# A change to a kernel

A Trainium2 kernel in raw Bass. Each change is traced through the code before it is run; then its result is given, and at the end why.

## The inputs

The reference program's inputs, by name, type and shape:

~~~text
x: float32 [4, 512, 512]
fside_BxS2xS2_0: float32 [4, 512, 512]
ctx_1024: float32 [4, 512, 256]
L0_attn_q_weight: float32 [512, 512]
L0_attn_k_weight: float32 [512, 512]
L0_attn_v_weight: float32 [512, 512]
L0_attn_o_weight: float32 [512, 512]
L0_attn_q_bias: float32 [512]
L0_attn_k_bias: float32 [512]
L0_attn_v_bias: float32 [512]
L0_attn_o_bias: float32 [512]
L0_ffn_router_w: float32 [8, 512]
L0_ffn_w1: float32 [2048, 512]
L0_ffn_b1: float32 [2048]
L0_ffn_w2: float32 [512, 2048]
L0_ffn_b2: float32 [512]
~~~

## The kernel

This version passes the check below. Parts that the changes do not touch are left out, as marked.

~~~python
from contextlib import ExitStack
import concourse.bass as bass
from concourse import mybir
F32, BF16, U32, I32 = mybir.dt.float32, mybir.dt.bfloat16, mybir.dt.uint32, mybir.dt.int32
ALU, ACT, AX = mybir.AluOpType, mybir.ActivationFunctionType, mybir.AxisListType
RMAX = bass.bass_isa.ReduceOp.max
RABS = bass.bass_isa.ReduceOp.absmax
P = 128
B, S, D = 4, 512, 512
T = B * S
NT = T // P
CT = D // P
HEADS, DH = 32, 16
CHUNK = 64
NC = T // CHUNK
GH = 4
NG = HEADS // GH
NI = B * NG
KB = S // P
QMAX = 7.0
ROUND = 12582912.0
LN_EPS = 1e-5
E, CAP, FF = 8, 128, 2048
# ... lines 24 to 29 left out
RING = 4
MROW = 96
Q_PARTS = (0, 0, 0, 1, 1, 2)
K_PARTS = (0, 1, 2, 0, 1, 0)
class Own:
    def __init__(self, eng, sem):
        self.eng, self.sem, self.n = eng, sem, 0
    def __call__(self, ins):
        self.n += 1
        ins.then_inc(self.sem, 1)
        self.eng.wait_ge(self.sem, self.n)
def decoder_kernel(nc, x, fside, ctxw, wq, wk, wv, wo, bq, bk, bv, bo, router, w1, b1, w2, b2, out, stop="all"):
    ctx = ExitStack()
    with ctx:
        def sb(name, shape, dt=F32):
            return ctx.enter_context(nc.sbuf_tensor(name, shape, dt))
        def sem(name):
            return ctx.enter_context(nc.semaphore(name))
        def dram(name, shape, dt=F32):
# ... lines 49 to 56 stand in the diff
        WR = slab[4][:, 0:4096].rearrange("p (r o d) -> p r o d", r=2, o=CT)
        WI = slab[4][:, 4096:6144].bitcast(BF16).rearrange("p (r o d) -> p r o d", r=2, o=CT)
# ... lines 59 to 69 stand in the diff
            a = slab[n][:, lo:lo + (width * 4 if dt == F32 else width * 2)]
            a = a if dt == F32 else a.bitcast(BF16)
# ... lines 72 to 75 left out
        def turned(lo, w):
            return slab[4][:, lo:lo + w * 2].bitcast(BF16).rearrange("p (i t) -> p i t", i=w // P)
        LXT, LWT = [turned(2048, w) for w in DIN], [turned(3072, w) for w in DIN]
        LH, LA, LSG = tiles(4, 4096, D), tiles(4, 6144, FFH), tiles(4, 7168, FFH)
        DIAG = slab[2][:, 0:1536].rearrange("p (a d) -> p a d", a=3)
        ROWW = slab[2][:, 1536:2048]
        LXM, LWM = slab[2][:, 2048:2560], slab[2][:, 2560:3072]
        WRAW1 = slab[2][:, :].rearrange("p (j d) -> p j d", d=D)
        WRAW2 = slab[2][:, :].rearrange("p (o f) -> p o f", o=CT)
        W1T = slab[3][:, :].rearrange("p (c f) -> p c f", c=CT)
        W2T = slab[4][:, :].rearrange("p (j o) -> p j o", o=D)
# ... lines 87 to 113 stand in the diff
        lsc, lin = sb("lsc", [P, 2, CT]), sb("lin", [P, 2, CT])
        wbf = WB[:, :, :, :].rearrange("p a b c -> p (a b c)").bitcast(F32)
        at = [0]
        def route(*shape, dt=F32):
            n = 1
            for d in shape:
# ... lines 120 to 129 left out
        RWT = route(CT, E)
# ... lines 131 to 147 left out
        assert at[0] <= 4096
        b1col = sb("b1col", [P, FT])
        b2row = WOT[:, 0]
        YR = WOT[:, 1:3]
        PS = ctx.enter_context(nc.psum_tensor("PS", [P, 8, 512], F32))
        WTRB = PS[:, 4:6, :].rearrange("p a b -> p (a b)").bitcast(BF16).rearrange("p (i o) -> p i o", i=CT)
# ... lines 154 to 165 stand in the diff
        dve_own, pool_own, act_own = sem("dve_own"), sem("pool_own"), sem("act_own")
        consts = sem("consts")
        wi_ready, wb_tr, wo_tr, wb_out, wo_out = (sem(n) for n in ("wi_ready", "wb_tr", "wo_tr", "wb_out", "wo_out"))
        ve_ready, rstd_ready, rows_ready, rows_tr, rows_out = (
            sem(n) for n in ("ve_ready", "rstd_ready", "rows_ready", "rows_tr", "rows_out"))
        tm_ready, tmax_ready, qs_ready, q_dve, q_pool = (
            sem(n) for n in ("tm_ready", "tmax_ready", "qs_ready", "q_dve", "q_pool"))
        dg_ready, swrow_ready, swrow_out, cb_ready, ab_ready, cbrow_ready, cvd_out, cbb_in = (
            sem(n) for n in ("dg_ready", "swrow_ready", "swrow_out", "cb_ready", "ab_ready", "cbrow_ready", "cvd_out",
                             "cbb_in"))
        qk_mm, qk_scaled, qk_added, qk_h, qk_r, qk_m, qk_l = (
            sem(n) for n in ("qk_mm", "qk_scaled", "qk_added", "qk_h", "qk_r", "qk_m", "qk_l"))
        split_out = sem("split_out")
        v_mm, v_scaled, v_added = sem("v_mm"), sem("v_scaled"), sem("v_added")
        at_ready = sem("at_ready")
        qk_in = [sem(f"qk_in{r}") for r in range(RING)]
        s_ready, s_free, ms_ready, mt_ready, mt_copied = (
            sem(n) for n in ("s_ready", "s_free", "ms_ready", "mt_ready", "mt_copied"))
        mrow_in = [sem("mrow_in0"), sem("mrow_in1")]
# ... lines 185 to 191 stand in the diff
        l_max, l_maxt, l_ratio, l_root, l_diag, l_row, l_xs, l_scale, l_scaled, l_q, l_qt, l_rowt, l_out = (
            sem("l_" + n) for n in ("max", "maxt", "ratio", "root", "diag", "row", "xs", "scale", "scaled", "q", "qt",
                                    "rowt", "out"))
        l_mm, l_h, l_silu = sem("l_mm"), sem("l_h"), sem("l_silu")
        x2_done, x2_out, w1_in, w2_in, b12_in, rw_in, meta_init = (
            sem(n) for n in ("x2_done", "x2_out", "w1_in", "w2_in", "b12_in", "rw_in", "meta_init"))
        wt_tr, wt_out, rwt_ready, logit_mm, lg_ready, lg_exp = (
            sem(n) for n in ("wt_tr", "wt_out", "rwt_ready", "logit_mm", "lg_ready", "lg_exp"))
        oh_ready, cum_ready, any_ready, rank_ready, dest_ready, meta_out, meta_in = (
            sem(n) for n in ("oh_ready", "cum_ready", "any_ready", "rank_ready", "dest_ready", "meta_out", "meta_in"))
        sid_ready, xg_in, xg_zero = sem("sid_ready"), sem("xg_in"), sem("xg_zero")
        f1_mm, gelu_out, f2_mm, y_ready, y_out = (sem(n) for n in ("f1_mm", "gelu_out", "f2_mm", "y_ready", "y_out"))
        dump = sem("dump")
        def steps(eng, body):
            for i in range(RING):
                body(i, i, True)
            with eng.Fori(1, NI // RING - 1) as n:
                for r in range(RING):
# ... lines 210 to 215 stand in the diff
        block = ctx.enter_context(nc.Block())
        @block.sync
        def _(sp):
# ... lines 219 to 223 left out
            for b in range(B):
                sp.dma_start(X[:, 4 * b:4 * b + 4], x[b].rearrange("(t p) d -> p t d", p=P)).then_inc(x_in[b], 16)
# ... lines 226 to 237 left out
            for u in range(2):
                sp.dma_start(CBB[64 * u:64 * u + 64],
                             CVD[0].rearrange("(t u) d -> u t d", u=2)[u:u + 1].broadcast_to([64, NT, D])).then_inc(cbb_in, 16)
            for k in range(8):
                m, o = k // 4, k % 4
                sp.wait_ge(qk_l, k + 1)
# ... lines 244 to 249 stand in the diff
                    for j, part in enumerate(parts):
                        src = QKS[m][part][bass.ds(i, 1)].rearrange("a (h j) q -> (a j) h q", h=GH)
                        sp.dma_start(dst[DH * j:DH * j + DH, r], src).then_inc(qk_in[r], 16)
# ... lines 253 to 293 stand in the diff
            sp.wait_ge(cvd_out, 32)
            for u in range(2):
                sp.dma_start(CBB[64 * u:64 * u + 64],
                             CVD[1].rearrange("(t u) d -> u t d", u=2)[u:u + 1].broadcast_to([64, NT, D])).then_inc(cbb_in, 16)
            sp.wait_ge(o_added, NT)
            for n in range(2 * B):
                if n >= 2:
                    sp.wait_ge(l_xs, n - 1)
                src = (fside, ctxw)[n % 2][n // 2]
                sp.dma_start(LW[n % 2], src.rearrange("(o p) d -> p o d", p=P)).then_inc(lw_in[n % 2], 16)
            sp.dma_start(RWRAW[0:E], router).then_inc(rw_in, 16)
            sp.dma_start(b1col[:, :], b1.rearrange("(j p) -> p j", p=P), allow_slow_non_contiguous=True).then_inc(b12_in, 16)
            sp.dma_start(b2row, b2.unsqueeze(0).broadcast_to([P, D])).then_inc(b12_in, 16)
            sp.wait_ge(l_h, 8 * B)
            sp.dma_start(WRAW1, w1.rearrange("(j p) d -> p j d", p=P)).then_inc(w1_in, 16)
            sp.wait_ge(x2_done, B)
            for b in range(B):
                sp.dma_start(out[b].rearrange("(t p) d -> p t d", p=P), X[:, 4 * b:4 * b + 4]).then_inc(x2_out, 16)
# ... lines 312 to 314 left out
            sp.dma_start(WRAW2, w2.rearrange("(o p) f -> p o f", p=P)).then_inc(w2_in, 16)
            sp.wait_ge(meta_out, 16 * NT)
# ... lines 317 to 325 stand in the diff
            own = Own(pool, pool_own)
            own(nc.gpsimd.memset(identf[:, :], 0.0))
            nc.gpsimd.affine_select(out=identf[:, :], in_=identf[:, :], compare_op=ALU.not_equal, fill=1.0, base=0,
                                    pattern=[[-1, P]], channel_multiplier=1).then_inc(consts, 1)
            own(nc.gpsimd.memset(half[:, :], -0.5))
            nc.gpsimd.memset(ones[:, :], 1.0).then_inc(consts, 1)
            nc.gpsimd.memset(rnd[:, :], ROUND).then_inc(consts, 1)
            def inv_std(k, n=NT):
                pool.wait_ge(ve_ready, k)
                nc.gpsimd.tensor_tensor(rstd[:, 0:n], ve[:, 0:n], half[:, 0:n], ALU.pow).then_inc(rstd_ready, 1)
            def quantise(k):
# ... lines 337 to 362 stand in the diff
                nc.gpsimd.tensor_tensor(V[:, t // KB, :, t % KB], HB[:, t % 4].rearrange("p (g c) -> p g c", g=NG),
                                        CBB[:, t].rearrange("p (g c) -> p g c", g=NG), ALU.add).then_inc(v_added, 1)
            pool.wait_ge(v_added, NT)
            own(nc.gpsimd.memset(VST[:, :, :, :, DH:32], 1.0))
            def body(i, r, more):
                wait(pool, pv_done, KB * (i - 1))
                src = slab[4][:, bass.ds(i * (KB * 64), KB * 64)].rearrange("p (k h j) -> p k h j", k=KB, h=GH)
                for k in range(KB):
# ... lines 371 to 376 stand in the diff
                pool.wait_ge(o_scaled, t + 1)
                nc.gpsimd.tensor_tensor(HB[:, t % 4], HB[:, t % 4], CBB[:, t], ALU.add).then_inc(o_added, 1)
            inv_std(2)
            own(nc.gpsimd.memset(ls[:, :], 0.5))
            for n in range(2 * B):
# ... lines 382 to 419 left out
        def _(dve):
# ... lines 421 to 441 left out
            def norm(k):
                if k == 1:
                    for b in range(B):
                        dve.wait_ge(x_in[b], 16)
                moments(X, NT, (1, 3)[k - 1])
                for t in range(NT):
                    if t >= 4:
                        dve.wait_ge(rows_tr, NT * (k - 1) + t - 3)
                    nc.vector.tensor_scalar(HB[:, t % 4], X[:, t], mv[:, t, 0:1], rstd[:, t:t + 1],
# ... lines 451 to 458 stand in the diff
                own(nc.vector.tensor_scalar(flat["cbias"], flat["sc"], 0.5, None, ALU.mult))
# ... lines 460 to 490 stand in the diff
                dve.wait_ge(q_dve, 3 * k)
            weight(0)
# ... lines 493 to 497 left out
            for n, (m, row) in enumerate(((2, SWV), (3, SWO))):
# ... lines 499 to 515 left out
            nc.vector.tensor_copy(SWO[:, :], PS[:, 4, :]).then_inc(ab_ready, 1)
            dve.wait_ge(ab_ready, 1)
            def rest(k):
                dve.wait_ge(qk_h, k + 1)
                nc.vector.tensor_tensor(XF[:, k % 2], XF[:, k % 2], SPLIT[:, k % 2, 0], ALU.subtract).then_inc(qk_r, 1)
            for k in range(8):
                m, o = k // 4, k % 4
                dve.wait_ge(qk_mm, k + 1)
                if k >= 2:
# ... lines 525 to 532 stand in the diff
            for t in range(NT):
                dve.wait_ge(v_mm, t + 1)
                if t >= 4:
                    dve.wait_ge(v_added, t - 3)
# ... lines 537 to 568 stand in the diff
            nc.vector.tensor_tensor(cbrow[:, :], PS[0:NC, 7, :], cbrow[:, :], ALU.add).then_inc(cbrow_ready, 1)
            def residual(t):
                dve.wait_ge(o_added, t + 1)
                nc.vector.tensor_tensor(X[:, t], X[:, t], HB[:, t % 4], ALU.add).then_inc(x1_done, 1)
            for t in range(NT):
# ... lines 574 to 576 left out
                nc.vector.scalar_tensor_tensor(HB[:, t % 4], PS[:, t % 4], s0col[:, t:t + 1], SWO[:, :],
                                               ALU.mult, ALU.mult).then_inc(o_scaled, 1)
# ... lines 579 to 662 left out
            def prefix(total, a, b, count):
                src, step = total, 1
                while step < count:
                    dst = a if src is not a else b
                    own(nc.vector.tensor_copy(dst[:, 0:step], src[:, 0:step]))
                    own(nc.vector.tensor_tensor(dst[:, step:count], src[:, step:count], src[:, 0:count - step], ALU.add))
                    src, step = dst, 2 * step
# ... lines 670 to 705 left out
        def _(pe):
# ... lines 707 to 737 left out
            for n in range(2):
                nc.tensor.matmul(PS[:, 3 + n, :], ones[:, :], HB[:, 2 * n], start=True, stop=True).then_inc(swrow_ready, 1)
            pe.wait_ge(qs_ready, 1)
            for m in range(2):
# ... lines 742 to 751 stand in the diff
            pe.wait_ge(ab_ready, 1)
            for k in range(8):
                m, o = k // 4, k % 4
                if k >= 2:
                    pe.wait_ge(qk_scaled, k - 1)
# ... lines 757 to 763 stand in the diff
                    pe.wait_ge(qk_scaled, 8)
# ... lines 765 to 789 stand in the diff
                    pe.wait_ge(vst_ready, i + 1)
                    wait(pe, cx_copied, i)
                for h in range(GH):
# ... lines 793 to 832 stand in the diff
            pe.wait_ge(probs, 8 * NI)
            for t in range(NT):
# ... lines 835 to 841 stand in the diff
            LPX = PS[:, 4:6].rearrange("p a b -> p (a b)").bitcast(BF16)
            LPW = PS[:, 6:8].rearrange("p a b -> p (a b)").bitcast(BF16)
            for n in range(2 * B):
# ... lines 845 to 847 left out
                for a, m in enumerate((LXM, LWM)):
# ... lines 849 to 870 left out
            pe.wait_ge(l_h, 8 * B)
            norm(2)
            pe.wait_ge(rw_in, 16)
            for i in range(CT):
                ins = nc.tensor.transpose(PS[:, 0, E * i:E * i + E], RWRAW[0:E, P * i:P * i + P], identf[0:E, 0:E])
            ins.then_inc(rwt_ready, 1)
            pe.wait_ge(rwt_ready, 2)
# ... lines 878 to 884 stand in the diff
            for j in range(FT):
                if j >= 2:
                    pe.wait_ge(wt_out, j - 1)
                for i in range(CT):
                    ins = nc.tensor.transpose(PS[:, 6 + j % 2, P * i:P * i + P], WRAW1[:, j, P * i:P * i + P], identf[:, :])
# ... lines 890 to 926 left out
        def _(act):
            def weight(m):
                act.wait_ge(wb_tr, m + 1)
                nc.scalar.activation(WB[:, m], WTRB, ACT.Copy).then_inc(wb_out, 1)
                act.wait_ge(wo_tr, m + 1)
                nc.scalar.activation(WT3[:, m] if m < 3 else WOT[:, :, :], PS[:, 0:4, :], ACT.Copy).then_inc(wo_out, 1)
            def norm(k, dst=HT, count=NT):
# ... lines 934 to 940 stand in the diff
            norm(1)
            weight(2)
            weight(3)
            def second(k):
                act.wait_ge(qk_r, k + 1)
                nc.scalar.activation(SPLIT[:, k % 2, 1], XF[:, k % 2], ACT.Copy).then_inc(qk_m, 1)
            act.wait_ge(q_dve, 3)
            act.wait_ge(q_pool, 1)
            for k in range(8):
                act.wait_ge(qk_added, k + 1)
                if k >= 2:
                    act.wait_ge(split_out, 48 * (k - 1))
                nc.scalar.activation(SPLIT[:, k % 2, 0], XF[:, k % 2], ACT.Copy).then_inc(qk_h, 1)
                if k:
# ... lines 955 to 973 stand in the diff
                    if pair == 0:
# ... lines 975 to 986 stand in the diff
                w = DIN[n % 2]
                act.wait_ge(l_scale, 2 * n + 1)
                for k, m in enumerate((LXS, LWS)):
# ... lines 990 to 1014 left out
            act.wait_ge(x2_out, 16 * B)
# ... lines 1016 to 1019 left out
                    nc.scalar.activation(HID[h][:, j], PS[:, n % 4], ACT.Gelu, bias=b1col[:, j:j + 1]).then_inc(gelu_out, 1)
_INS = ["x", "fside_BxS2xS2_0", "ctx_1024", "L0_attn_q_weight", "L0_attn_k_weight", "L0_attn_v_weight",
        "L0_attn_o_weight", "L0_attn_q_bias", "L0_attn_k_bias", "L0_attn_v_bias", "L0_attn_o_bias",
        "L0_ffn_router_w", "L0_ffn_w1", "L0_ffn_b1", "L0_ffn_w2", "L0_ffn_b2"]
STOP = "all"
def kernel(**inputs):
    import numpy as _np
    import concourse.bacc as _bacc
    from concourse import mybir as _mybir
    from concourse.bass_utils import run_bass_kernel_spmd as _run
# ... lines 1030 to 1039 left out
~~~

## The check

Each version is built for the chip and then run in the instruction-level simulator with its race detector on. The run must end, and the outputs must be finite and agree with the reference within bounds. A version can fail by a data race, a semaphore race, a deadlock, NaN or inf, wrong values, a read of memory that it has not written, or a refusal by the build. The simulator fills memory that was never written with NaN and refuses most reads of bytes that still belong to an earlier tile. The race detector takes semaphore waits and drains, with what follows from them, as order. Queue order serves between TensorE's matmuls and transposes, except in the row-tile case below; on another engine it does not order a compute instruction's write after an earlier compute instruction's read, whatever the distance. It also counts as data races, when nothing orders them, two engines on one PSUM bank and 32-partition quadrant, reads included; two matmuls from different row tiles of one tiling mode into one bank and quadrant; and two Pool instructions in which different Q7 cores both read or both write the same 16 partitions, the cores being counted from each operand's start partition. A wait on an engine's compute instruction covers its earlier compute instructions. Most reads of SBUF or PSUM bytes last written under another tensor's name are refused, padding included.

## Change 1, to the kernel above

~~~diff
--- before.py
+++ after.py
@@ -49,8 +49,9 @@
             return nc.dram_tensor(name, shape, dt, kind="Internal").ap()
         slab = [sb(f"slab{i}", [P, 8192]) for i in range(5)]
         X = slab[0][:, :].rearrange("p (t d) -> p t d", d=D)
-        HT = slab[1][:, :].rearrange("p (c t) -> p c t", c=CT)
-        QT = slab[2][:, 0:4096].bitcast(BF16).rearrange("p (c t) -> p c t", c=CT)
+        HT = slab[1][:, :].rearrange("p (b c t) -> p b c t", b=B, c=CT)
+        QT = slab[2][:, 0:4096].bitcast(BF16).rearrange("p (b c t) -> p b c t", b=B, c=CT)
+        QTF = slab[2][:, 0:4096].bitcast(BF16)
         XF = slab[2][:, 4096:8192].rearrange("p (r t) -> p r t", r=2)
         SPLIT = slab[1][:, 0:6144].bitcast(BF16).rearrange("p (r s t) -> p r s t", r=2, s=3)
         WT3 = slab[3][:, 0:6144].rearrange("p (m i o) -> p m i o", m=3, i=CT)
@@ -59,11 +60,10 @@
         WTMP = slab[4][:, 6144:8192].rearrange("p (o d) -> p o d", o=CT)
         V = slab[4][:, :].rearrange("p (b g k c) -> p b g k c", b=B, g=NG, k=KB)
         CBB = slab[3][:, :].rearrange("p (t d) -> p t d", d=D)
-        QP = slab[1][:, 0:4096].bitcast(BF16).rearrange("p (r h q) -> p r h q", r=RING, h=GH)
-        KP = slab[1][:, 4096:8192].bitcast(BF16).rearrange("p (r h q) -> p r h q", r=RING, h=GH)
+        QP = slab[2][:, 0:4096].bitcast(BF16).rearrange("p (r h q) -> p r h q", r=RING, h=GH)
+        KP = slab[2][:, 4096:8192].bitcast(BF16).rearrange("p (r h q) -> p r h q", r=RING, h=GH)
         PROB = slab[3][:, :].rearrange("p (k h q) -> p k h q", k=KB, h=GH)
-        CX4 = slab[1][:, :].rearrange("p (c b q) -> p c b q", c=CT, b=B)
-        RB4 = slab[2][:, :].rearrange("p (c b q) -> p c b q", c=CT, b=B)
+        CTX = slab[1][:, :].rearrange("p (g q) -> p g q", q=S)
         H2 = slab[1][:, :].rearrange("p (t d) -> p t d", d=D)
         DIN = (D, FFH)
         def tiles(n, lo, width, dt=F32):
@@ -87,27 +87,28 @@
         XG = slab[2][:, 0:4096].rearrange("p (t d) -> p t d", d=D)
         XGT = slab[2][:, 4096:8192].rearrange("p (c t) -> p c t", c=CT)
         HID = [slab[n][:, :].rearrange("p (j t) -> p j t", t=S) for n in range(2)]
+        SPREAD = slab[4][:, 0:DH * P]
         WB = sb("WB", [P, 4, CT, D], BF16)
         WOT = sb("WOT", [P, CT, D])
         HB = sb("HB", [P, 4, D])
         SWV, SWO = sb("SWV", [P, D]), sb("SWO", [P, D])
         identf, ones = sb("identf", [P, P]), sb("ones", [P, P])
         identb = sb("identb", [P, P], BF16)
-        CXS = slab[2][:, 0:1024].rearrange("p (r q) -> p r q", r=2)
-        VST = slab[2][:, 1024:2048].rearrange("p (r k h c) -> p r k h c", r=2, k=KB, h=GH)
+        CXS = HB[:, 0:2]
+        VST = HB[:, 2:4].rearrange("p r (k h c) -> p r k h c", k=KB, h=GH)
         stats = sb("stats", [P, NT, 6])
         mv = sb("mv", [P, NT, 2])
         ve, rstd, half = sb("ve", [P, NT]), sb("rstd", [P, NT]), sb("half", [P, NT])
         sw, swi, wamax = sb("sw", [P, 4, CT]), sb("swi", [P, 4, CT]), sb("wamax", [P, CT])
         bcol = sb("bcol", [P, 2, CT])
         cbrow = sb("cbrow", [NC, D])
-        small = {n: sb(n, [P, CT, NC]) for n in ("mx", "mn", "cbias", "cmax", "ind", "pw", "inv", "pws", "sc")}
+        small = {n: sb(n, [P, CT * NC]) for n in ("mx", "mn", "cbias", "cmax", "ind", "pw", "inv", "pws", "sc")}
         tm, tmaxb, s0, s0i = sb("tm", [P, NC]), sb("tmaxb", [P, NC]), sb("s0", [P, NC]), sb("s0i", [P, NC])
         s0col = sb("s0col", [P, NT])
         AQ, BQ = sb("AQ", [P, 2, CT, NC]), sb("BQ", [P, 2, CT, NC])
-        NM = sb("NM", [P, RING, 16])
-        MS = slab[2][:, 2176:2192].bitcast(BF16).rearrange("p (a s c) -> p a s c", a=2, s=2)
-        MT = slab[2][0:16, 2048:2176].bitcast(BF16).rearrange("p (a q) -> p a q", a=2)
+        NM = SWV[:, 144:144 + 16 * RING].rearrange("p (r n) -> p r n", r=RING)
+        MS = SWV[:, 128:144].bitcast(BF16).rearrange("p (a s c) -> p a s c", a=2, s=2)
+        MT = SWV[0:16, 0:128].bitcast(BF16).rearrange("p (a q) -> p a q", a=2)
         rnd = sb("rnd", [P, 1])
         lmax = sb("lmax", [P, 2, CT])
         lr, ls, lsi = sb("lr", [P, CT]), sb("ls", [P, CT]), sb("lsi", [P, CT])
@@ -154,12 +155,19 @@
         QKS = [dram(f"{n}_split", [3, NI, GH * DH, S], BF16) for n in "qk"]
         CVD = [dram(f"chunk_bias_rows{n}", [NC, D]) for n in range(2)]
         METAD = dram("slot_tokens", [SLOTS, 2])
-        CX = dram("ctx_raw", [NI, P, S])
-        RD = dram("inv_den", [P, S])
+        CBT = small["mn"][:, :].rearrange("p (c n) -> p c n", c=CT)
+        DEN = dram("denominators", [NI * GH, S])
+        BCN = B * CT * (S // CHUNK)
         def bc(ap):
-            return ap.unsqueeze(3).broadcast_to([P, ap.shape[1], NC, CHUNK])
+            return ap.unsqueeze(2).broadcast_to([P, ap.shape[1], CHUNK])
         def by_chunk(ap):
-            return ap.rearrange("p c (n k) -> p c n k", k=CHUNK)
+            return ap.rearrange("p (n k) -> p n k", k=CHUNK)
+        def over_channels(ap):
+            return ap[:, :].rearrange("p (b c n) -> p c b n", b=B, c=CT)
+        Q_DVE = 96
+        def quantised(lo, hi):
+            a = slab[1][:, CHUNK * lo:CHUNK * hi]
+            return a, by_chunk(a)
         x_in = [sem(f"x_in{b}") for b in range(B)]
         w_in = [sem(f"w_in{m}") for m in range(4)]
         b_in = sem("b_in")
@@ -185,7 +193,7 @@
         st_ready, probs, vst_ready, pv_done, cx_copied = (
             sem(n) for n in ("st_ready", "probs", "vst_ready", "pv_done", "cx_copied"))
         cx_out = [sem("cx_out0"), sem("cx_out1")]
-        den_in, rd_ready, rd_out, cx_in, rb_in = (sem(n) for n in ("den_in", "rd_ready", "rd_out", "cx_in", "rb_in"))
+        den_in, rd_ready, rb_mm = (sem(n) for n in ("den_in", "rd_ready", "rb_mm"))
         norm_done = sem("norm_done")
         bo_in, o_mm, o_scaled, o_added, x1_done = (sem(n) for n in ("bo_in", "o_mm", "o_scaled", "o_added", "x1_done"))
         lw_in = [sem("lw_in0"), sem("lw_in1")]
@@ -210,6 +218,21 @@
                     body(n * RING + r, r, True)
             for i in range(NI - RING, NI):
                 body(i, i % RING, i + 1 < NI)
+        ORDER = [(0, 0), (1, 0), (0, 1), (1, 1), (2, 0), (2, 1), (3, 0), (3, 1)]
+        DONE = {k: ORDER.index((k, 1)) for k in range(KB)}
+        LEAD = [[("S", 1 + (2 * s + 4 + e) // 16, (2 * s + 4 + e) % 16) for e in range(2)]
+                + [("M", 1, s // 4)] * (s % 4 == 3) for s in range(8)]
+        TURN = [item for part in LEAD for item in part]
+        SBANK = (0, 1, 7)
+        MTP = PS[0:16, SBANK[2], 0:64].bitcast(BF16)
+        assert all(n % 3 == 2 for n, item in enumerate(TURN) if item[0] == "M") and len(TURN) % 3 == 0
+        def exists(j):
+            return not isinstance(j, int) or 0 <= j < NI
+        def turns(i, lo=0, hi=len(TURN)):
+            for n in range(lo, hi):
+                kind, ahead, m = TURN[n]
+                if exists(i + ahead):
+                    yield kind, i + ahead, m, n
         def wait(eng, semaphore, value):
             if not isinstance(value, int) or value > 0:
                 eng.wait_ge(semaphore, value)
@@ -244,6 +267,7 @@
                 for s in range(3):
                     sp.dma_start(QKS[m][s].rearrange("(b g) r q -> (g r) b q", b=B)[P * o:P * o + P],
                                  SPLIT[:, k % 2, s].rearrange("p (b q) -> p b q", b=B)).then_inc(split_out, 16)
+            sp.wait_ge(v_mm, NT)
             sp.wait_ge(split_out, 16 * 24)
             def load_qk(i, r):
                 for m, (dst, parts) in enumerate(((QP, Q_PARTS), (KP, K_PARTS))):
@@ -253,41 +277,20 @@
             for i in range(3):
                 load_qk(i, i)
             def body(i, r, more):
-                if not isinstance(i, int) or i + 3 < NI:
+                if exists(i + 3):
                     wait(sp, st_ready, 8 * i)
                     load_qk(i + 3, (r + 3) % RING)
-            def mrow(j, r, pair):
-                sp.wait_ge(mt_copied, 2 * j + pair + 1)
-                for s in range(2):
-                    sp.dma_start(QP[MROW + s:MROW + s + 1, r, 2 * pair:2 * pair + 2].rearrange("a h (t q) -> a (h t) q", q=P),
-                                 MT[8 * s:8 * s + 8, pair]).then_inc(mrow_in[pair], 16)
-            def sp_body(i, r, more):
-                mrow(i, r, 1)
-                body(i, r, more)
-                if more:
-                    mrow(i + 1, (r + 1) % RING, 0)
-            mrow(0, 0, 0)
-            steps(sp, sp_body)
-            sp.wait_ge(cx_out[0], 16 * (NI // 2))
-            sp.wait_ge(cx_out[1], 16 * (NI // 2))
-            CXv = CX.rearrange("i (h r) q -> i h r q", h=GH)
-            sp.dma_start(HB[:, 0], CXv[:, :, DH, :].rearrange("i h q -> (i h) q")).then_inc(den_in, 16)
-            for gl in range(2):
+                sp.wait_ge(cx_copied, i + 1)
+                g = (i - r % 2) // 2 if isinstance(i, int) else (i - r % 2) * S
                 for h in range(GH):
-                    p0 = 64 * gl + DH * h
-                    src = CXv.rearrange("(b c g) h r q -> g h r c b q", b=B, g=2)[gl, h, 0:DH]
-                    for c in range(CT):
-                        sp.dma_start(CX4[p0:p0 + DH, c], src[:, c]).then_inc(cx_in, 16)
-            sp.wait_ge(rd_ready, 1)
-            sp.dma_start(RD, HB[:, 1]).then_inc(rd_out, 16)
-            sp.wait_ge(rd_out, 16)
-            RDv = RD.rearrange("(b c g h) q -> g h c b q", b=B, g=2, h=GH)
-            for gl in range(2):
-                for h in range(GH):
-                    p0 = 64 * gl + DH * h
-                    for c in range(CT):
-                        sp.dma_start(RB4[p0:p0 + DH, c],
-                                     RDv[gl, h, c].unsqueeze(0).broadcast_to([DH, B, S])).then_inc(rb_in, 16)
+                    p0 = 64 * (r % 2) + DH * h
+                    dst = CTX[p0:p0 + DH, g] if isinstance(i, int) else slab[1][p0:p0 + DH, bass.ds((i - r % 2) * (S // 2), S)]
+                    sp.dma_start(dst, CXS[32 * h:32 * h + DH, r % 2]).then_inc(cx_out[r % 2], 16)
+                sp.dma_start(DEN[bass.ds(i * GH, GH)], CXS[DH:P:32, r % 2]).then_inc(cx_out[r % 2], 16)
+            steps(sp, body)
+            for c in cx_out:
+                sp.wait_ge(c, 5 * 16 * (NI // 2))
+            sp.dma_start(HB[:, 0], DEN).then_inc(den_in, 16)
             sp.dma_start(cbrow[:, :], bo.unsqueeze(0).broadcast_to([NC, D])).then_inc(bo_in, 16)
             sp.wait_ge(cbrow_ready, 2)
             sp.dma_start(CVD[1], cbrow[:, :]).then_inc(cvd_out, 16)
@@ -317,9 +320,9 @@
             sp.dma_start(SMETA, METAD.rearrange("(t p) k -> p t k", p=P)).then_inc(meta_in, 16)
             sp.wait_ge(y_out, 16 * ST)
             if stop == "ctx":
-                sp.wait_ge(norm_done, 1)
+                sp.wait_ge(norm_done, 16)
                 for b in range(B):
-                    sp.dma_start(out[b].rearrange("(c p) q -> p c q", p=P), CX4[:, :, b]).then_inc(dump, 16)
+                    sp.dma_start(out[b].rearrange("(c p) q -> p c q", p=P), CTX[:, 4 * b:4 * b + 4]).then_inc(dump, 16)
                 sp.wait_ge(dump, 64)
         @block.gpsimd
         def _(pool):
@@ -337,26 +340,20 @@
                 pool.wait_ge(tm_ready, k)
                 nc.gpsimd.partition_all_reduce(tmaxb[:, :], tm[:, :], P, RMAX).then_inc(tmax_ready, 1)
                 pool.wait_ge(qs_ready, k)
-                v = by_chunk(HT[:, 3:4])
-                own(nc.gpsimd.tensor_tensor(v, v, bc(small["cbias"][:, 3:4]), ALU.subtract))
-                own(nc.gpsimd.tensor_tensor(v, v, bc(small["inv"][:, 3:4]), ALU.mult))
-                own(nc.gpsimd.tensor_scalar(HT[:, 3:4], HT[:, 3:4], ROUND, ROUND, ALU.add, ALU.subtract))
-                nc.gpsimd.tensor_tensor(by_chunk(QT[:, 3:4]), v, bc(small["pws"][:, 3:4]), ALU.mult).then_inc(q_pool, 1)
+                flat, v = quantised(Q_DVE, BCN)
+                own(nc.gpsimd.tensor_tensor(v, v, bc(small["cbias"][:, Q_DVE:]), ALU.subtract))
+                own(nc.gpsimd.tensor_tensor(v, v, bc(small["inv"][:, Q_DVE:]), ALU.mult))
+                own(nc.gpsimd.tensor_scalar(flat, flat, ROUND, ROUND, ALU.add, ALU.subtract))
+                nc.gpsimd.tensor_tensor(by_chunk(QTF[:, CHUNK * Q_DVE:]), v, bc(small["pws"][:, Q_DVE:]),
+                                        ALU.mult).then_inc(q_pool, 1)
             inv_std(1)
             quantise(1)
-            pool.wait_ge(ab_ready, 1)
             def third(k):
                 pool.wait_ge(qk_m, k + 1)
                 nc.gpsimd.tensor_tensor(SPLIT[:, k % 2, 2], XF[:, k % 2], SPLIT[:, k % 2, 1],
                                         ALU.subtract).then_inc(qk_l, 1)
             for k in range(8):
-                m, o = k // 4, k % 4
-                pool.wait_ge(qk_scaled, k + 1)
-                v = by_chunk(XF[:, k % 2:k % 2 + 1])
-                nc.gpsimd.tensor_tensor(v, v, bc(BQ[:, m, o:o + 1]), ALU.add).then_inc(qk_added, 1)
-                if k:
-                    third(k - 1)
-            third(7)
+                third(k)
             pool.wait_ge(cbb_in, 32)
             for t in range(NT):
                 pool.wait_ge(v_scaled, t + 1)
@@ -371,6 +368,9 @@
                     ins = nc.gpsimd.tensor_copy(VST[:, r % 2, k, :, 0:DH], src[:, k])
                 ins.then_inc(vst_ready, 1)
             steps(pool, body)
+            pool.wait_ge(vst_ready, NI)
+            nc.gpsimd.tensor_copy(SPREAD.rearrange("p (r j) -> p r j", j=DH),
+                                  identf[:, :].unsqueeze(2).broadcast_to([P, P, DH])).then_inc(consts, 1)
             quantise(2)
             pool.wait_ge(cbb_in, 64)
             for t in range(NT):
@@ -451,8 +451,8 @@
                                             ALU.subtract, ALU.mult).then_inc(rows_ready, 1)
             def quantise(k):
                 s = small
-                v = HT.rearrange("p c (n k) -> p (c n) k", k=CHUNK)
-                flat = {n: s[n][:, :, :].rearrange("p c n -> p (c n)") for n in s}
+                _, v = quantised(0, BCN)
+                flat = {n: s[n][:, :] for n in s}
                 own(nc.vector.tensor_reduce(flat["mx"], v, AX.X, ALU.max))
                 own(nc.vector.tensor_reduce(flat["mn"], v, AX.X, ALU.min))
                 own(nc.vector.tensor_tensor(flat["sc"], flat["mx"], flat["mn"], ALU.add))
@@ -460,31 +460,35 @@
                 own(nc.vector.tensor_tensor(flat["mx"], flat["mx"], flat["cbias"], ALU.subtract))
                 own(nc.vector.tensor_tensor(flat["mn"], flat["cbias"], flat["mn"], ALU.subtract))
                 own(nc.vector.tensor_tensor(flat["cmax"], flat["mx"], flat["mn"], ALU.max))
-                nc.vector.tensor_reduce(tm[:, :], s["cmax"][:, :, :].rearrange("p c n -> p n c"), AX.X,
+                nc.vector.tensor_reduce(tm[:, :].rearrange("p (b n) -> p b n", b=B),
+                                        s["cmax"][:, :].rearrange("p (b c n) -> p b n c", b=B, c=CT), AX.X,
                                         ALU.max).then_inc(tm_ready, 1)
+                own(nc.vector.tensor_copy(flat["mn"].rearrange("p (c b n) -> p c b n", b=B, c=CT), over_channels(s["cbias"])))
                 own(nc.vector.memset(flat["pw"], 2.0 ** -7))
                 dve.wait_ge(tmax_ready, k)
-                tb = tmaxb[:, :].unsqueeze(1).broadcast_to([P, CT, NC])
+                def each_tile(ap):
+                    return ap[:, :].rearrange("p (b n) -> p b n", b=B).unsqueeze(2).broadcast_to([P, B, CT, NC // B])
+                def four(ap):
+                    return ap[:, :].rearrange("p (b c n) -> p b c n", b=B, c=CT)
+                own(nc.vector.tensor_copy(four(s["mx"]), each_tile(tmaxb)))
                 for j in range(7):
-                    own(nc.vector.scalar_tensor_tensor(s["ind"][:, :, :], s["cmax"][:, :, :], 2.0 ** (7 - j), tb,
+                    own(nc.vector.scalar_tensor_tensor(flat["ind"], flat["cmax"], 2.0 ** (7 - j), flat["mx"],
                                                        ALU.mult, ALU.is_gt))
-                    own(nc.vector.scalar_tensor_tensor(s["pw"][:, :, :], s["ind"][:, :, :], 1.0, s["pw"][:, :, :],
-                                                       ALU.add, ALU.mult))
+                    own(nc.vector.scalar_tensor_tensor(flat["pw"], flat["ind"], 1.0, flat["pw"], ALU.add, ALU.mult))
                 own(nc.vector.tensor_scalar(s0[:, :], tmaxb[:, :], 1.0 / QMAX, None, ALU.mult))
-                own(nc.vector.tensor_tensor(s["sc"][:, :, :], s["pw"][:, :, :],
-                                            s0[:, :].unsqueeze(1).broadcast_to([P, CT, NC]), ALU.mult))
+                own(nc.vector.tensor_tensor(four(s["sc"]), four(s["pw"]), each_tile(s0), ALU.mult))
                 own(nc.vector.tensor_scalar(flat["sc"], flat["sc"], 1e-9, None, ALU.max))
                 own(nc.vector.reciprocal(flat["inv"], flat["sc"]))
                 own(nc.vector.tensor_scalar(s0[:, :], s0[:, :], 1e-9, None, ALU.max))
                 own(nc.vector.reciprocal(s0i[:, :], s0[:, :]))
-                nc.vector.tensor_tensor(s["pws"][:, :, :], s["sc"][:, :, :],
-                                        s0i[:, :].unsqueeze(1).broadcast_to([P, CT, NC]), ALU.mult).then_inc(qs_ready, 1)
+                nc.vector.tensor_tensor(four(s["pws"]), four(s["sc"]), each_tile(s0i), ALU.mult).then_inc(qs_ready, 1)
                 dve.wait_ge(qs_ready, k)
-                v = by_chunk(HT[:, 0:3])
-                own(nc.vector.tensor_tensor(v, v, bc(s["cbias"][:, 0:3]), ALU.subtract))
-                own(nc.vector.tensor_tensor(v, v, bc(s["inv"][:, 0:3]), ALU.mult))
-                own(nc.vector.tensor_scalar(HT[:, 0:3], HT[:, 0:3], ROUND, ROUND, ALU.add, ALU.subtract))
-                nc.vector.tensor_tensor(by_chunk(QT[:, 0:3]), v, bc(s["pws"][:, 0:3]), ALU.mult).then_inc(q_dve, 1)
+                part, v = quantised(0, Q_DVE)
+                own(nc.vector.tensor_tensor(v, v, bc(s["cbias"][:, 0:Q_DVE]), ALU.subtract))
+                own(nc.vector.tensor_tensor(v, v, bc(s["inv"][:, 0:Q_DVE]), ALU.mult))
+                own(nc.vector.tensor_scalar(part, part, ROUND, ROUND, ALU.add, ALU.subtract))
+                nc.vector.tensor_tensor(by_chunk(QTF[:, 0:CHUNK * Q_DVE]), v, bc(s["pws"][:, 0:Q_DVE]),
+                                        ALU.mult).then_inc(q_dve, 1)
                 for u in range(2):
                     nc.vector.tensor_copy(s0col[64 * u:64 * u + 64, :],
                                           s0[64 * u:64 * u + 64, :].rearrange("p (t u) -> p u t", u=2)[:, u]).then_inc(q_dve, 1)
@@ -525,8 +529,10 @@
                     dve.wait_ge(qk_l, k - 1)
                 ps = PS[:, 4 * (k % 2):4 * (k % 2) + 4].rearrange("p a (n k) -> p (a n) k", k=CHUNK)
                 nc.vector.tensor_tensor(XF[:, k % 2].rearrange("p (n k) -> p n k", k=CHUNK), ps,
-                                        AQ[:, m, o].unsqueeze(2).broadcast_to([P, NC, CHUNK]),
-                                        ALU.mult).then_inc(qk_scaled, 1)
+                                        bc(AQ[:, m, o]), ALU.mult).then_inc(qk_scaled, 1)
+                dve.wait_ge(qk_scaled, k + 1)
+                v = by_chunk(XF[:, k % 2])
+                nc.vector.tensor_tensor(v, v, bc(BQ[:, m, o]), ALU.add).then_inc(qk_added, 1)
                 if k:
                     rest(k - 1)
             rest(7)
@@ -537,32 +543,36 @@
                 nc.vector.scalar_tensor_tensor(HB[:, t % 4], PS[:, t % 4], s0col[:, t:t + 1], SWV[:, :],
                                                ALU.mult, ALU.mult).then_inc(v_scaled, 1)
             dve.wait_ge(split_out, 16 * 24)
+            dve.wait_ge(qk_l, 8)
             nc.vector.memset(KP[MROW:MROW + 2], 1.0).then_inc(at_ready, 1)
             dve.wait_ge(qk_r, 8)
-            def maxima(j, r):
-                for m in range(16):
+            def maxima(i, r, lo=0):
+                for kind, j, m, n in turns(i, lo):
+                    if kind == "M":
+                        continue
+                    ring = (r + TURN[n][1]) % RING
                     dve.wait_ge(s_ready, 16 * j + m + 1)
-                    nc.vector.tensor_reduce(NM[:, r, m:m + 1], PS[:, m % 2, :], AX.X, ALU.max,
+                    nc.vector.tensor_reduce(NM[:, ring, m:m + 1], PS[:, SBANK[n % 3], :], AX.X, ALU.max,
                                             negate=True).then_inc(s_free, 1)
                     if m % 8 == 7:
                         pair = m // 8
                         dve.wait_ge(s_free, 16 * j + m + 1)
-                        wait(dve, mt_ready, 2 * j)
-                        nc.vector.tensor_copy(MS[:, pair, 0], NM[:, r, 8 * pair:8 * pair + 8]).then_inc(ms_ready, 1)
+                        wait(dve, mt_ready, 2 * j + pair - 1)
+                        nc.vector.tensor_copy(MS[:, pair, 0], NM[:, ring, 8 * pair:8 * pair + 8]).then_inc(ms_ready, 1)
                         dve.wait_ge(ms_ready, 4 * j + 2 * pair + 1)
-                        nc.vector.tensor_tensor(MS[:, pair, 1], NM[:, r, 8 * pair:8 * pair + 8], MS[:, pair, 0],
+                        nc.vector.tensor_tensor(MS[:, pair, 1], NM[:, ring, 8 * pair:8 * pair + 8], MS[:, pair, 0],
                                                 ALU.subtract).then_inc(ms_ready, 1)
-            maxima(0, 0)
-            def body(i, r, more):
-                if more:
-                    maxima(i + 1, (r + 1) % RING)
-            steps(dve, body)
+            maxima(-2, -2, 13)
+            maxima(-1, -1)
+            steps(dve, lambda i, r, more: maxima(i, r))
             dve.wait_ge(den_in, 16)
             nc.vector.reciprocal(HB[:, 1], HB[:, 0]).then_inc(rd_ready, 1)
-            dve.wait_ge(cx_in, 16 * 32)
-            dve.wait_ge(rb_in, 16 * 32)
-            nc.vector.tensor_tensor(slab[1][:, :], slab[1][:, :], slab[2][:, :], ALU.mult).then_inc(norm_done, 1)
-            dve.wait_ge(norm_done, 1)
+            for c in cx_out:
+                dve.wait_ge(c, 5 * 16 * (NI // 2))
+            for n in range(B * CT):
+                dve.wait_ge(rb_mm, n + 1)
+                nc.vector.tensor_tensor(CTX[:, n], CTX[:, n], PS[:, n % 8], ALU.mult).then_inc(norm_done, 1)
+            dve.wait_ge(norm_done, B * CT)
             quantise(2)
             dve.wait_ge(cb_ready, 4)
             dve.wait_ge(bo_in, 16)
@@ -742,10 +752,10 @@
                 for o in range(CT):
                     for i in range(CT):
                         ins = nc.tensor.matmul(PS[:, m, NC * o:NC * o + NC], WT3[:, m, i, P * o:P * o + P],
-                                               small["cbias"][:, i], start=i == 0, stop=i == CT - 1)
+                                               CBT[:, i], start=i == 0, stop=i == CT - 1)
                 ins.then_inc(cb_ready, 1)
             for i in range(CT):
-                ins = nc.tensor.matmul(PS[0:NC, 2, :], small["cbias"][:, i], WT3[:, 2, i], start=i == 0, stop=i == CT - 1)
+                ins = nc.tensor.matmul(PS[0:NC, 2, :], CBT[:, i], WT3[:, 2, i], start=i == 0, stop=i == CT - 1)
             ins.then_inc(cb_ready, 1)
             pe.wait_ge(q_dve, 3)
             pe.wait_ge(q_pool, 1)
@@ -757,7 +767,7 @@
                 for q in range(4):
                     for i in range(CT):
                         ins = nc.tensor.matmul(PS[:, 4 * (k % 2) + q, :], WB[:, m, i, P * o:P * o + P],
-                                               QT[:, i, S * q:S * q + S], start=i == 0, stop=i == CT - 1)
+                                               QT[:, q, i], start=i == 0, stop=i == CT - 1)
                 ins.then_inc(qk_mm, 1)
             for t in range(NT):
                 if t == 0:
@@ -765,25 +775,32 @@
                 if t >= 4:
                     pe.wait_ge(v_scaled, t - 3)
                 for i in range(CT):
-                    ins = nc.tensor.matmul(PS[:, t % 4, :], QT[:, i, P * t:P * t + P], WB[:, 2, i], start=i == 0,
+                    ins = nc.tensor.matmul(PS[:, t % 4, :], QT[:, t // 4, i, P * (t % 4):P * (t % 4) + P], WB[:, 2, i], start=i == 0,
                                            stop=i == CT - 1)
                 ins.then_inc(v_mm, 1)
             pe.wait_ge(v_scaled, NT)
             pe.wait_ge(at_ready, 1)
-            MTP = PS[0:16, 7, 0:64].bitcast(BF16)
-            ORDER = [(0, 0), (1, 0), (0, 1), (1, 1), (2, 0), (2, 1), (3, 0), (3, 1)]
-            DONE = {k: ORDER.index((k, 1)) for k in range(KB)}
-            def scores(j, r, m):
-                if m == 0:
-                    pe.wait_ge(qk_in[r], j * (192 // RING) + (192 - 192 // RING * r))
-                wait(pe, s_free, 16 * j + (m - 1))
-                h, t = m // 4, m % 4
-                nc.tensor.matmul(PS[:, m % 2, :], QP[0:MROW, r, h, P * t:P * t + P], KP[0:MROW, r, h, :],
-                                 start=True, stop=True).then_inc(s_ready, 1)
-            def turn_maxima(j, pair):
-                pe.wait_ge(ms_ready, 4 * j + 2 * pair + 2)
-                wait(pe, mt_copied, 2 * j + pair)
-                nc.tensor.transpose(MTP, MS[:, pair].rearrange("p s c -> p (s c)"), identb[:, :]).then_inc(mt_ready, 1)
+            def ahead(i, r, lo, hi):
+                for kind, j, m, n in turns(i, lo, hi):
+                    back = 3
+                    while isinstance(i, int) and i + TURN[n - back][1] - (n < back) >= NI:
+                        back += 3
+                    before, ago, unit = TURN[n - back]
+                    j3 = i + ago - (n < back)
+                    if before == "S":
+                        wait(pe, s_free, 16 * j3 + unit + 1)
+                    else:
+                        wait(pe, mt_copied, 2 * j3 + unit + 1)
+                    if kind == "M":
+                        pe.wait_ge(ms_ready, 4 * j + 2 * m + 2)
+                        nc.tensor.transpose(MTP, MS[:, m].rearrange("p s c -> p (s c)"), identb[:, :]).then_inc(mt_ready, 1)
+                        continue
+                    ring = (r + TURN[n][1]) % RING
+                    if m == 0:
+                        pe.wait_ge(qk_in[ring], j * (192 // RING) + (192 - 192 // RING * ring))
+                    h, t = m // 4, m % 4
+                    nc.tensor.matmul(PS[:, SBANK[n % 3], :], QP[0:MROW, ring, h, P * t:P * t + P], KP[0:MROW, ring, h, :],
+                                     start=True, stop=True).then_inc(s_ready, 1)
             def context(i, r, k):
                 pe.wait_ge(probs, 8 * i + DONE[k] + 1)
                 if k == 0:
@@ -793,40 +810,40 @@
                     ins = nc.tensor.matmul(PS[32 * h:32 * h + 32, 6, :], VST[:, r % 2, k, h, :], PROB[:, k, h, :],
                                            start=k == 0, stop=k == KB - 1)
                 ins.then_inc(pv_done, 1)
-            for m in range(16):
-                scores(0, 0, m)
-                if m == 11:
-                    turn_maxima(0, 0)
             def body(i, r, more):
+                lo = 0
                 for s, (k, pair) in enumerate(ORDER):
-                    if s == 0:
-                        pe.wait_ge(mrow_in[0], 32 * (i + 1))
-                    if s == 2:
-                        pe.wait_ge(mrow_in[1], 32 * (i + 1))
+                    if s in (0, 2):
+                        pe.wait_ge(mrow_in[pair], 32 * (i + 1))
                     wait(pe, probs, 8 * i + s - 1)
                     for h in range(2):
                         ins = nc.tensor.matmul(PS[:, 2 + 2 * (s % 2) + h, :],
                                                KP[0:MROW + 2, r, 2 * pair + h, P * k:P * k + P],
                                                QP[0:MROW + 2, r, 2 * pair + h, :], start=True, stop=True)
                     ins.then_inc(st_ready, 1)
-                    if s == 0:
-                        turn_maxima(i, 1)
-                    if more:
-                        scores(i + 1, (r + 1) % RING, 2 * s)
-                        scores(i + 1, (r + 1) % RING, 2 * s + 1)
-                        if s == 6:
-                            turn_maxima(i + 1, 0)
-                    if s == 4:
-                        context(i, r, 0)
-                    if s == 5:
-                        context(i, r, 1)
-                    if s == 7:
-                        context(i, r, 2)
-                        context(i, r, 3)
+                    if s == 1 and not (isinstance(i, int) and i == 0):
+                        context(i - 1, (r - 1) % RING, 3)
+                    ahead(i, r, lo, lo + len(LEAD[s]))
+                    lo += len(LEAD[s])
+                    if s in (4, 5, 7):
+                        context(i, r, (4, 5, 7).index(s))
+            ahead(-2, -2, 13, 18)
+            ahead(-1, -1, 0, 18)
             steps(pe, body)
+            context(NI - 1, RING - 1, 3)
+            pe.wait_ge(rd_ready, 1)
+            pe.wait_ge(consts, 4)
+            pe.wait_ge(probs, 8 * NI)
+            pe.wait_ge(cx_copied, NI)
+            for n in range(B * CT):
+                if n >= 8:
+                    pe.wait_ge(norm_done, n - 7)
+                nc.tensor.matmul(PS[:, n % 8], SPREAD[:, P * n:P * n + P], HB[:, 1],
+                                 start=True, stop=True).then_inc(rb_mm, 1)
+            pe.wait_ge(norm_done, B * CT)
             pe.wait_ge(qs_ready, 2)
             for i in range(CT):
-                ins = nc.tensor.matmul(PS[0:NC, 7, :], small["cbias"][:, i], WOT[:, i], start=i == 0, stop=i == CT - 1)
+                ins = nc.tensor.matmul(PS[0:NC, 7, :], CBT[:, i], WOT[:, i], start=i == 0, stop=i == CT - 1)
             ins.then_inc(cb_ready, 1)
             pe.wait_ge(q_dve, 6)
             pe.wait_ge(q_pool, 2)
@@ -835,7 +852,7 @@
                 if t >= 4:
                     pe.wait_ge(o_scaled, t - 3)
                 for i in range(CT):
-                    ins = nc.tensor.matmul(PS[:, t % 4, :], QT[:, i, P * t:P * t + P], WB[:, 3, i], start=i == 0,
+                    ins = nc.tensor.matmul(PS[:, t % 4, :], QT[:, t // 4, i, P * (t % 4):P * (t % 4) + P], WB[:, 3, i], start=i == 0,
                                            stop=i == CT - 1)
                 ins.then_inc(o_mm, 1)
             pe.wait_ge(o_scaled, NT)
@@ -878,7 +895,7 @@
             pe.wait_ge(rows_out, 2 * NT)
             for t in range(NT):
                 for i in range(CT):
-                    ins = nc.tensor.matmul(PS[:, 1, E * t:E * t + E], HT[:, i, P * t:P * t + P], RWT[:, i], start=i == 0,
+                    ins = nc.tensor.matmul(PS[:, 1, E * t:E * t + E], HT[:, t // 4, i, P * (t % 4):P * (t % 4) + P], RWT[:, i], start=i == 0,
                                            stop=i == CT - 1)
             ins.then_inc(logit_mm, 1)
             pe.wait_ge(w1_in, 16)
@@ -934,7 +951,8 @@
                 for t in range(count):
                     n = NT * (k - 1) + t
                     act.wait_ge(rows_tr, n + 1)
-                    nc.scalar.activation(dst[:, :, P * t:P * t + P], PS[:, 6 + t % 2].rearrange("p (c q) -> p c q", c=CT),
+                    nc.scalar.activation(HT[:, t // 4, :, P * (t % 4):P * (t % 4) + P] if dst is HT
+                                         else dst[:, :, P * t:P * t + P], PS[:, 6 + t % 2].rearrange("p (c q) -> p c q", c=CT),
                                          ACT.Copy).then_inc(rows_out, 1)
             weight(0)
             weight(1)
@@ -955,19 +973,19 @@
                     second(k - 1)
             second(7)
             act.wait_ge(v_added, NT)
-            ORDER = [(0, 0), (1, 0), (0, 1), (1, 1), (2, 0), (2, 1), (3, 0), (3, 1)]
-            MTP = PS[0:16, 7, 0:64].bitcast(BF16)
-            def copy_maxima(j, pair):
+            def copy_maxima(j, r, pair):
                 act.wait_ge(mt_ready, 2 * j + pair + 1)
                 wait(act, mrow_in[pair], 32 * j)
                 nc.scalar.activation(MT[:, pair], MTP, ACT.Copy).then_inc(mt_copied, 1)
-            copy_maxima(0, 0)
+                act.wait_ge(mt_copied, 2 * j + pair + 1)
+                for part in range(2):
+                    act.dma_start(QP[MROW + part:MROW + part + 1, r % RING, 2 * pair:2 * pair + 2]
+                                  .rearrange("a h (t q) -> a (h t) q", q=P),
+                                  MT[8 * part:8 * part + 8, pair]).then_inc(mrow_in[pair], 16)
             def copy_context(i, r):
                 act.wait_ge(pv_done, KB * i + KB)
-                wait(act, cx_out[r % 2], 8 * (i - r % 2))
+                wait(act, cx_out[r % 2], 40 * (i - r % 2))
                 nc.scalar.activation(CXS[:, r % 2], PS[:, 6, :], ACT.Copy).then_inc(cx_copied, 1)
-                act.wait_ge(cx_copied, i + 1)
-                act.dma_start(CX[bass.ds(i, 1)].rearrange("a p q -> (a p) q"), CXS[:, r % 2]).then_inc(cx_out[r % 2], 16)
             def body(i, r, more):
                 for s, (k, pair) in enumerate(ORDER):
                     act.wait_ge(st_ready, 8 * i + s + 1)
@@ -975,12 +993,14 @@
                         wait(act, pv_done, KB * (i - 1) + k + 1)
                     nc.scalar.activation(PROB[:, k, 2 * pair:2 * pair + 2], PS[:, 2 + 2 * (s % 2):4 + 2 * (s % 2), :],
                                          ACT.Exp).then_inc(probs, 1)
-                    if s == 0:
-                        copy_maxima(i, 1)
-                    if s == 6 and more:
-                        copy_maxima(i + 1, 0)
-                copy_context(i, r)
+                    if s == 2 and not (isinstance(i, int) and i == 0):
+                        copy_context(i - 1, (r - 1) % RING)
+                    if s in (4, 7) and exists(i + 1):
+                        copy_maxima(i + 1, r + 1, s // 7)
+            copy_maxima(0, 0, 0)
+            copy_maxima(0, 0, 1)
             steps(act, body)
+            copy_context(NI - 1, RING - 1)
             LPX = PS[:, 4:6].rearrange("p a b -> p (a b)").bitcast(BF16)
             LPW = PS[:, 6:8].rearrange("p a b -> p (a b)").bitcast(BF16)
             for n in range(2 * B):
~~~

### Trace

1. Hunks in order.
- HT, QT: batch-major layout. QP, KP move to slab2, CTX takes slab1, SPREAD slab4[0:2048], CXS and VST go into HB, NM/MS/MT into SWV. `small` becomes flat [P,128].
- CBT aliases "mn". DEN replaces CX/RD. `bc`, `by_chunk`, `quantised`, Q_DVE=96.
- Semaphores: rb_mm replaces rd_out, cx_in, rb_in.
- TURN schedule on banks 0, 1, 7.
- SP: waits v_mm, loses mrow, gains five context DMAs per group.
- Pool: the bias add leaves; SPREAD is built with consts.
- DVE: quantise, bias add, maxima, normalisation.
- PE: CBT, QT indices, `ahead`, delayed context 3, SPREAD matmuls.
- ACT: HT destination, mrow DMAs, delayed copy_context.

2. Layout sizes. NC=32, BCN=4·4·8=128, 128·64=8192 columns, which fills slab1. QTF has 8192 bf16. DVE takes 0:6144 and Pool 6144:8192, disjoint. `QT[:, q, i]` is 512 tokens of batch q. Tokens of tile t sit in batch t//4 at P·(t%4). ACT writes HT with the same index.

3. Quantise. `tm` reduces "p b n c" over c, giving 32 values in (b n). "mn" is last read for cmax under `own`, then becomes CBT in (c b n); PE reads it after qs_ready. "mx" is free when tmaxb is copied over it. `each_tile` has strides 8, 0, 1: three free dims plus the partition, inside the 4-D layout the Trainium skill states for SBUF operands. Could quantise(2) overwrite CBT under PE? DVE met cb_ready from those matmuls long before (AQ, BQ and SWV follow it), and PE's v_mm stands between as well.

4. Bias add moved to DVE. `dve.wait_ge(qk_scaled, k + 1)` orders the in-place add; ACT reads after qk_added. Trip k=2: DVE waits qk_l≥1, i.e. third(0), which needs second(0), which ACT issues after h(1); rest(0) on DVE at k=1 gives qk_r=1. No cycle. third(k) writes SPLIT slot 2 after qk_m k+1, which follows ACT's split_out 48(k-1). That count is clean: DMAs of k-1 need second(k-1), issued after h(k).

5. Overlays in slab2. QP covers QT: `sp.wait_ge(v_mm, NT)` closes it. Does that wait starve v? CBB loads are issued earlier on SP, so no. KP covers XF: qk_l 8 implies every third, rest and second is done; SP saw it in its k loop and DVE has `dve.wait_ge(qk_l, 8)` before its memset.

6. Overlays in HB and SWV. VST has 4·4·32=512 per slot. Pool waits v_added NT before its memset; ACT waits the same before CXS and MT. NM ends at 144+64=208≤512. DVE writes NM only after s_ready, which PE gives after v_scaled NT, so SWV reads are over.

7. TURN. Indices 0..7 are units 4..11, 8 is M0, 9..12 are units 12..15, 13..16 are units 0..3 two groups ahead, 17 is M1. M falls on n%3=2, bank 7. Prologue (-2, 13..17): waits come to ≤0 for n=13, 14, 15; n=16 waits s_free≥1; M1 of -1 is skipped. Then i=-1: n=0 waits 3, n=1 waits 4, n=2 gets mt_copied 0. Is bank 7 unguarded there, last used by unit 1 at n=14? It needs s_free≥2, and n=1 already waited 4.

8. i=-1 onward: n=8 waits s_free 10 and ms_ready 2; n=11 waits mt_copied 1; n=17 waits s_free 18 and ms_ready 4. Middle i=8: n=0 looks at j3=9 unit 2, s_free 147; n=2 waits mt_copied 18, given by copy_maxima(8, pair 1) plus M1 of group 8: j3=8, 2·8+2=18. Correct.
End, i=30: n=13..16 are dropped; n=17 steps back from 14 (group 32) to 11, s_free 16·31+15=511. i=31 yields nothing.

9. DVE side: same order and banks. Unit 7 or 15 waits mt_ready 2j+pair-1, exactly the prior transpose of that MS pair. That wait also orders NM reuse four groups later.

10. ACT mrow. copy_maxima(i+1, 0) at s=4 needs M0, issued at PE s=3; PE n=11 at s=5 needs mt_copied from it, and ACT reaches it with st_ready 8i+5. M1 at s=7 feeds the pair 1 copy. Next body's s=0 waits mrow_in[0]≥32(i+2): two DMAs of 16 per group. Group i+1's pair 0 DMAs come after PE passed its group i wait, so counts do not mix. MT reuse waits 32j.

11. Delayed context. PE s=1 of body i issues context(i-1,3): probs 8(i-1)+8. ACT copies after exp s=2 with pv_done 4i; context(i,0) at s=4 waits cx_copied i. PROB k=3 at s=6 waits pv_done 4i. Pool waits pv_done 4(i-1), covering all of group i-2. No cycle.

12. SP body i waits cx_copied i+1, reached in ACT's body i+1. Does this stall loads? Group i+2, needed at PE body i s=6, is issued in SP body i-1, which starts after cx_copied i-1, reached in ACT body i-1. In time. Ring reuse waits st_ready 8i.

13. Context DMAs. i=5, r=1: dynamic column (5-1)·256=1024=2·512, group 2; partitions 64+16h. Five DMAs of 16 per group, 80; ACT waits 40(i-r%2): i=2 gives 80, i=3 gives 80. Final 1280 matches. The denominator source is partitions 16, 48, 80, 112, stepped in dim 0; VST's ones fill them. Target slab1 is free: SPLIT DMAs were waited for.

14. Normalisation. SPREAD column c selects row c//16; tile n, m gives 8n+m//16 = 4i+h, the DEN row. Pool waits vst_ready NI before overwriting V. Banks: probs 8·NI covers 2..5 and ACT's bank 7 reads, cx_copied NI covers 6, rd_ready covers DVE's 0, 1, 7. n=8 waits norm_done≥1. HB[:,1] is written after den_in, itself issued after all cx_out.

15. consts 4: three printed Pool increments plus SPREAD's. The line making identb is left out; any increment there is not shown, so the count stands at four.

16. Later: cb_ready reaches 4, PE waits norm_done 16 before bank 7. HB writes by DVE follow rb_mm, which comes after VST's readers on PE.

17. No fault found. The riskiest new access is bank 7 shared by scores and transposes; `wait(pe, mt_copied, 2 * j3 + unit + 1)` and its s_free twin close it. Remaining doubt lies in the hidden consts users and operand acceptance. The version is expected to pass.

Verdict before the run: it passes the check (chance of passing: 83 in 100).

### Result

The version passed the check.

## Why change 1 passed

A near version failed with a data race:

~~~text
RaceCondition: Single-core race (core 0)
WRITE(slab2) without proper synchronization with prior op READ(slab2) which is PE instruction #359, but this WRITE is only synchronized with PE instructions through #358. The current op is SDMA packets on HWDGE queue of SP (qSPDynamicHW) engines 0,1,2,3,4,5,6,7,8,9,10,11,12,13,14,15 (#38 on engine 0).
Prior Instruction I-3655 :  PE Matmult wait:S[qk_scaled]>=8 out=[dt.float32@PS_set:[[4096, 128], [1, 512]]] in=[dt.bfloat16@WB_set+4096:[[8192, 128], [1, 512]], dt.bfloat16@slab2_set:[[16384, 128], [1, 128]]] start_tensor_calc=True stop_tensor_calc=False tile_size=(128, 128) tile_position=(0, 0) 
[cut]
~~~

From that version to this one:

~~~diff
--- before.py
+++ after.py
@@ -268,4 +268,5 @@
                     sp.dma_start(QKS[m][s].rearrange("(b g) r q -> (g r) b q", b=B)[P * o:P * o + P],
                                  SPLIT[:, k % 2, s].rearrange("p (b q) -> p b q", b=B)).then_inc(split_out, 16)
+            sp.wait_ge(v_mm, NT)
             sp.wait_ge(split_out, 16 * 24)
             def load_qk(i, r):
@@ -543,4 +544,5 @@
                                                ALU.mult, ALU.mult).then_inc(v_scaled, 1)
             dve.wait_ge(split_out, 16 * 24)
+            dve.wait_ge(qk_l, 8)
             nc.vector.memset(KP[MROW:MROW + 2], 1.0).then_inc(at_ready, 1)
             dve.wait_ge(qk_r, 8)
@@ -781,6 +783,9 @@
             def ahead(i, r, lo, hi):
                 for kind, j, m, n in turns(i, lo, hi):
-                    before, ago, unit = TURN[n - 3]
-                    j3 = i + ago - (n < 3)
+                    back = 3
+                    while isinstance(i, int) and i + TURN[n - back][1] - (n < back) >= NI:
+                        back += 3
+                    before, ago, unit = TURN[n - back]
+                    j3 = i + ago - (n < back)
                     if before == "S":
                         wait(pe, s_free, 16 * j3 + unit + 1)
@@ -1037,5 +1042,5 @@
         "L0_attn_o_weight", "L0_attn_q_bias", "L0_attn_k_bias", "L0_attn_v_bias", "L0_attn_o_bias",
         "L0_ffn_router_w", "L0_ffn_w1", "L0_ffn_b1", "L0_ffn_w2", "L0_ffn_b2"]
-STOP = "ctx"
+STOP = "all"
 def kernel(**inputs):
     import numpy as _np
~~~

The easiest place to break is the move of `QP` onto the columns of slab2 that hold `QT`. The v matmuls still read `QT[:, t // 4, i, ...]` when SP is ready to start `load_qk`. `sp.wait_ge(v_mm, NT)` keeps this right, because a wait on a PE compute instruction covers its earlier compute instructions.

The near version lacked that line. SP had only `qk_l` and `split_out`, which follow from the q/k matmuls and not from v. Its message fits this: the PE read waits on `qk_scaled` at 8, takes `WB` at offset 4096 (m=2, the v weights) and 128 columns of slab2 as bf16. The write is a DMA on SP's queue, ordered only through PE #358, while the read is #359. The printed part names slab2 as the destination but not the columns; it is likely the first `QP` load. The rule comes from the message and the check: the overwrite needs a semaphore path from the reader.

The diff also adds a `dve.wait_ge`, changes the look-back in `ahead` and sets `STOP` from "ctx" to "all"; no run shows the effect of any of these alone, and none of them orders SP's load after the v matmuls. `dve.wait_ge(qk_l, 8)` states directly that the `KP` memset comes after the last `XF` readers; the `split_out` wait before it already implies this, because SP issues the last split DMAs only after `qk_l` reaches 8. The `while` in `ahead` matters at i=30, n=17: `TURN[14]` would ask for `s_free` 16·32+2=514, but only 512 increments exist, a hang (not run).

On a chip. No chip run of this version is shown, and a pass in the simulator leaves that open.

The trace in hindsight. The forecast was right. Step 5 decided it: it names `sp.wait_ge(v_mm, NT)` as what frees `QT`, and shows that the wait cannot starve v, since the CBB loads stand earlier on SP. Step 8 recounts correctly: 147, 18 and 511. The closing step ranks bank 7 as riskiest, while the near run broke at step 5's overlay; both were closed by quoted lines. Step 15 rested on left-out lines, as did step 3's claim that AQ, BQ and SWV follow `cb_ready`. The pass settles operand acceptance by this build, and shows no race from the `consts` count of 4 in the simulator; it does not show the hidden lines.

To carry over. When a buffer is moved onto another's bytes, list every reader of the old contents on every engine, and find for each a wait on the new writer's queue that follows from that reader. A wait tied to an earlier batch of the same engine's matmuls does not cover a later batch.
